# A change to a kernel

A Trainium2 kernel in raw Bass. Each change is traced through the code before it is run; then its result is given, and at the end why.

## The inputs

From the reference program:

~~~python
kernel_name = 'mk_adj_ffn_d1_adj_256_9159a9'
~~~

The reference program's inputs, by name, type and shape:

~~~text
x: float32 [8, 2048, 256]
adj: int32 [2048, 2048]
L0_gnn_W: float32 [256, 256]
L0_gnn_a: float32 [512, 1]
L0_ffn_router_w1: float32 [256, 128]
L0_ffn_router_b1: float32 [128]
L0_ffn_router_w2: float32 [128, 6]
L0_ffn_router_b2: float32 [6]
L0_ffn_expert_w1: float32 [6, 256, 256]
L0_ffn_expert_b1: float32 [6, 256]
L0_ffn_expert_w2: float32 [6, 256, 256]
L0_ffn_expert_b2: float32 [6, 256]
L0_ffn_expert_w3: float32 [6, 256, 256]
L0_ffn_expert_b3: float32 [6, 256]
~~~

## The kernel

This version passes the check below. Parts that the changes do not touch are left out, as marked.

~~~python
from contextlib import ExitStack
import numpy as np
import concourse.bass as bass
from concourse import mybir
ALU = mybir.AluOpType
ACT = mybir.ActivationFunctionType
AX = mybir.AxisListType
RMAX = bass.bass_isa.ReduceOp.max
F32 = mybir.dt.float32
F32R = mybir.dt.float32r
BF16 = mybir.dt.bfloat16
U8 = mybir.dt.uint8
I32 = mybir.dt.int32
U32 = mybir.dt.uint32
P = 128
BATCH, NODES, FEAT = 8, 2048, 256
TOKENS = BATCH * NODES
KF = FEAT // P
TILES = TOKENS // P
BT = NODES // P
GT = 2
GROUPS = TILES // GT
BG = BT // GT
GW = GT * P
EXPERTS, LAYERS, RH = 6, 3, 128
TOPK = 2
ROW = FEAT + 4
C_W2, C_DW, C_TOKEN, C_FIRST = range(FEAT, ROW)
CHUNK = 1024
CU = CHUNK // P
HALF = 512
HU = HALF // P
CHUNKS = TOPK * TOKENS // CHUNK + EXPERTS - 1
STRIDE = TOKENS + CHUNK
# ... lines 35 to 42 stand in the diff
SW = 2 * FEAT + 2
def at_least(eng, sem, value):
    if not (isinstance(value, int) and value <= 0):
        eng.wait_ge(sem, value)
def waits_apart(eng, passed, *waits):
    for sem, v in waits:
        at_least(eng, sem, v)
    eng.sem_inc(passed, 1)
def project_stage(nc, t, A):
    with ExitStack() as ctx:
        def sb(name, shape, dt):
            return ctx.enter_context(nc.sbuf_tensor(name, shape, dt))
        def sem(name):
            return ctx.enter_context(nc.semaphore(name))
# ... lines 57 to 63 left out
        xT_hi = sb("xT_hi", [P, 2, KF, GW], F32R)
        xT_lo = sb("xT_lo", [P, 2, KF, GW], F32R)
# ... lines 66 to 72 left out
        xsum = sb("xsum", [P, GROUPS, KF], F32)
# ... lines 74 to 77 left out
        ones = sb("ones_bf", [P, 2], BF16)
# ... lines 79 to 88 left out
        ps_T = ctx.enter_context(nc.psum_tensor("ps_T", [P, 2, KF, GW], F32))
        ps_h = ctx.enter_context(nc.psum_tensor("ps_h", [P, 2, GT, 512], F32))
        ps_deg = ctx.enter_context(nc.psum_tensor("ps_deg", [P, BT, 2], F32))
        ps_misc = ctx.enter_context(nc.psum_tensor("ps_misc", [P, 512], F32))
# ... lines 93 to 131 left out
        def batches(eng, body):
            body(0)
            with eng.Fori(1, BATCH) as b:
                body(b)
        @block.sync
        def _(sp):
# ... lines 138 to 140 left out
            def batch(b):
                for u in range(BG):
# ... lines 143 to 156 left out
        def _(pool):
            pool.memset(t.ident[:, :], 0.0).then_inc(ident_zero, 1)
            pool.memset(ones[:, :], 1.0).then_inc(consts, 1)
# ... lines 160 to 163 left out
            def batch(b):
                for s in range(2):
# ... lines 166 to 169 left out
                    pool.tensor_copy(t.adj[:, k, :], adj_bf[:, s, :]).then_inc(adj_halves, 1)
# ... lines 171 to 174 left out
        def _(pe):
            def transposes(n, s):
                at_least(pe, xlo_ready, n - 1)
                pe.wait_ge(xn_ready, (n + 1) * GT)
                for k in range(KF):
                    for u in range(GT):
                        last = pe.transpose(ps_T[:, s, k, u * P:(u + 1) * P], xn[:, s, u, k * P:(k + 1) * P],
                                            t.ident[:, :])
                last.then_inc(transposed, 1)
            def project(n, s):
                at_least(pe, scores_copied, n - 1)
                pe.wait_ge(xlo_ready, n + 1)
                for u in range(GT):
                    for i, (l, r) in enumerate([(xT_hi, w_hi), (xT_hi, w_lo), (xT_lo, w_hi)]):
                        for k in range(KF):
                            last = pe.matmul(ps_h[:, s, u, 0:FEAT + 2], l[:, s, k, u * P:(u + 1) * P], r[:, k, :],
                                             start=(i == 0 and k == 0), stop=(i == 2 and k == KF - 1))
                last.then_inc(h_ready, 1)
            def count(b, s):
                k = b * 2 + s
                pe.wait_ge(adj_halves, 2 * k + 1)
                for i in range(BT):
                    last = pe.matmul(ps_deg[:, i, :], adj_bf[:, s, i * P:(i + 1) * P], ones[:, :],
                                     start=(isinstance(b, int) and s == 0 and i == 0), stop=True,
                                     skip_group_check=True)
                last.then_inc(deg_counted, 1)
# ... lines 201 to 214 left out
            for k in range(KF):
                last = pe.matmul(ps_misc[0:BATCH, 0:FEAT], bsum[:, k, :], w[:, k, 0:FEAT],
                                 start=(k == 0), stop=(k == KF - 1))
            last.then_inc(hsum_ready, 1)
# ... lines 219 to 222 left out
        def _(act):
            act.wait_ge(consts, 2)
            def rows(n, s):
                act.wait_ge(meanvar_ready, (n + 1) * GT)
                act.activation(std[:, s, :], meanvar[:, s, :, 1], ACT.Sqrt, bias=eps[:, 0:1]).then_inc(std_ready, 1)
            def split(n, s):
                act.wait_ge(transposed, n + 1)
                at_least(act, h_ready, n - 1)
                for k in range(KF):
                    last = act.activation(xT_hi[:, s, k, :], ps_T[:, s, k, :], ACT.Copy,
                                          accum_out=xsum[:, n, k:k + 1])
                last.then_inc(xhi_ready, 1)
            def save(n, s, n2):
                act.wait_ge(h_ready, n + 1)
                at_least(act, h_saved[s], n2 * 16)
                act.activation(hsb[:, s, :, :], ps_h[:, s, :, 0:FEAT], ACT.Copy).then_inc(h_copied, 1)
# ... lines 239 to 251 left out
            split(GROUPS - 1, 1)
            save(GROUPS - 2, 0, GROUPS // 2 - 1)
            save(GROUPS - 1, 1, GROUPS // 2 - 1)
            act.wait_ge(exp_in, 1)
            act.activation(t.col_neg[:, :], rel[:, :], ACT.Exp, scale=SLOPE).then_inc(exps_ready, 1)
            act.activation(t.col_pos[:, :], relc[:, :], ACT.Exp).then_inc(exps_ready, 1)
            act.wait_ge(exp_in, 2)
            act.activation(t.row_pos[:, :], qc[:, :], ACT.Exp).then_inc(exps_ready, 1)
            act.activation(t.row_neg[:, :], qs[:, :], ACT.Exp).then_inc(exps_ready, 1)
            for s in range(2):
                act.wait_ge(h_saved[s], GROUPS // 2 * 16)
        @block.vector
        def _(dve):
            dve.wait_ge(weights_in, 32)
            for s in range(2):
                for k in range(KF):
                    last = dve.tensor_tensor_reduce(junk[:, s, k, :], w[:, k, 0:FEAT], arow[:, s, :], 1.0, 0.0, ALU.mult,
                                                    ALU.add, w[:, k, FEAT + s:FEAT + s + 1])
                    last.then_inc(wa_ready, 1)
# ... lines 271 to 273 left out
            dve.tensor_tensor(w_lo[:, :, :], w[:, :, :], w_hi[:, :, :].bitcast(F32), ALU.subtract).then_inc(wlo_ready, 1)
            def moments(n, s, n2):
                dve.wait_ge(x_in[s], (n2 + 1) * 16)
                for u in range(GT):
                    dve.bn_stats(stats[:, s, u, :], xin[:, s, u, :]).then_inc(stats_ready, 1)
                waits_apart(dve, stats_passed, (stats_ready, (n + 1) * GT))
                for u in range(GT):
                    dve.bn_aggr(meanvar[:, s, u, :], stats[:, s, u, :]).then_inc(meanvar_ready, 1)
            def normalise(n, s):
                dve.wait_ge(std_ready, n + 1)
                dve.reciprocal(rstd[:, s, :], std[:, s, :]).then_inc(rstd_ready, 1)
                dve.wait_ge(rstd_ready, n + 1)
                at_least(dve, transposed, n - 1)
                for u in range(GT):
                    dve.tensor_scalar(xn[:, s, u, :], xin[:, s, u, :], meanvar[:, s, u, 0:1], rstd[:, s, u:u + 1],
                                      ALU.subtract, ALU.mult).then_inc(xn_ready, 1)
            def split(n, s):
                dve.wait_ge(xhi_ready, n + 1)
                at_least(dve, h_ready, n - 1)
                dve.tensor_tensor(xT_lo[:, s, :, :], ps_T[:, s, :, :], xT_hi[:, s, :, :].bitcast(F32), ALU.subtract
                                  ).then_inc(xlo_ready, 1)
            def batch(b):
                for u in range(BG):
                    n = b * BG + u
                    moments(n, u % 2, b * (BG // 2) + u // 2)
                    if u or not isinstance(b, int):
                        normalise(n - 1, (u + 1) % 2)
                    if u > 1 or not isinstance(b, int):
                        split(n - 2, u % 2)
            batches(dve, batch)
            normalise(GROUPS - 1, 1)
            split(GROUPS - 2, 0)
            split(GROUPS - 1, 1)
            dve.wait_ge(xhi_ready, GROUPS)
            dve.tensor_reduce(bsum[:, :, :], xsum[:, :, :].rearrange("p (b g) k -> p k b g", b=BATCH), AX.X, ALU.add
                              ).then_inc(bsum_ready, 1)
            dve.wait_ge(scores_copied, GROUPS)
            s2 = score[:, :, 1]
            dve.tensor_reduce(mx[:, :], s2.rearrange("p (b t) -> p b t", b=BATCH), AX.X, ALU.max).then_inc(max_part, 1)
            dve.tensor_copy(s1[:, :], score[:, :, 0]).then_inc(s1_ready, 1)
            dve.tensor_scalar(t.neg_s2[:, :], s2, -1.0, None, ALU.mult).then_inc(tail, 1)
            dve.wait_ge(deg_counted, BT)
            dve.tensor_scalar(t.alone[:, :], ps_deg[:, :, 0], 0.0, None, ALU.is_equal).then_inc(tail, 1)
            dve.wait_ge(hsum_ready, 1)
            dve.tensor_scalar(hmean[:, :], ps_misc[0:BATCH, 0:FEAT], 1.0 / NODES, None, ALU.mult).then_inc(hmean_ready, 1)
# ... lines 319 to 322 left out
            peak = mb[:, :].unsqueeze(2).to_broadcast([P, BATCH, BT])
            dve.wait_ge(max_ready, 1)
            dve.tensor_tensor(of_batch(rel), s2.rearrange("p (b t) -> p b t", b=BATCH), peak, ALU.subtract).then_inc(tail, 1)
            dve.tensor_tensor(of_batch(q), score[:, :, 0].rearrange("p (b t) -> p b t", b=BATCH), peak, ALU.add).then_inc(tail, 1)
            dve.wait_ge(tail, 4)
            dve.tensor_scalar(relc[:, :], rel[:, :], CENTER, None, ALU.add).then_inc(exp_in, 1)
            dve.tensor_scalar(qs[:, :], q[:, :], SLOPE, None, ALU.mult).then_inc(tail, 1)
            dve.tensor_scalar(qc[:, :], q[:, :], -CENTER, None, ALU.add).then_inc(tail, 1)
# ... lines 331 to 333 left out
            dve.tensor_tensor(qs[:, :], qs[:, :], top[:, :], ALU.subtract).then_inc(tail, 1)
            dve.wait_ge(tail, 8)
            dve.tensor_tensor(qc[:, :], qc[:, :], top[:, :], ALU.subtract).then_inc(exp_in, 1)
            dve.wait_ge(exps_ready, 2)
            for i, col in enumerate((t.col_pos, t.col_neg)):
                dve.tensor_copy(t.col_parts[:, :, i, 0], col[:, :]).then_inc(tail, 1)
            dve.wait_ge(tail, 10)
            for i, col in enumerate((t.col_pos, t.col_neg)):
                dve.tensor_tensor(t.col_parts[:, :, i, 1], col[:, :], t.col_parts[:, :, i, 0].bitcast(F32),
                                  ALU.subtract).then_inc(tail, 1)
def attend_stage(nc, t, A):
    with ExitStack() as ctx:
        def sb(name, shape, dt):
            return ctx.enter_context(nc.sbuf_tensor(name, shape, dt))
        def sem(name):
            return ctx.enter_context(nc.semaphore(name))
# ... lines 350 to 357 stand in the diff
        xres = sb("xres", [P, 2, GT, FEAT], F32)
        att = sb("att", [P, GT, FEAT + 2], F32)
        expo = sb("expo", [P, GT, FEAT], F32)
        xrow = sb("xrow", [P, 2, GT, ROW], F32)
        xT = sb("xT_router", [P, KF, GW], F32)
        rh = sb("rh", [P, GW], F32)
        wr1 = sb("wr1", [P, KF, RH], F32)
        wr2 = sb("wr2", [P, EXPERTS], F32)
        br1 = sb("br1", [P, 1], F32)
        br2 = sb("br2", [P, EXPERTS], F32)
        eps = sb("eps2", [P, 1], F32)
        tri = sb("tri", [P, P], BF16)
        ones = sb("ones2", [P, P], BF16)
# ... lines 371 to 373 left out
        rden = sb("rden", [P, GT], F32)
# ... lines 375 to 378 left out
        logits = sb("logits", [P, GT, 8], F32)
        best = sb("best", [P, GT, 8], F32)
        bidx = sb("bidx", [P, GT, 8], U32)
        exin = sb("exin", [P, GT, EXPERTS + 1], F32)
        exout = sb("exout", [P, GT, EXPERTS + 1], F32)
# ... lines 384 to 390 stand in the diff
        posf = sb("posf", [P, GT, TOPK], F32)
        pos = sb("pos", [P, 2, GT, TOPK], I32)
        u_pos = [psum(f"u_pos{i}", [P, 512]) for i in range(GT)]
        u_neg = [psum(f"u_neg{i}", [P, 512]) for i in range(GT)]
        ps_xT = psum("ps_xT", [P, KF, GW])
        ps_rh = psum("ps_rh", [P, 512])
        ps_lg = psum("ps_lg", [P, 512])
        ps_rk = psum("ps_rk", [P, 512])
        lg = ps_lg[:, 0:GT * 8].rearrange("p (u e) -> p u e", u=GT)
        rk = ps_rk[:, 0:2 * GT * EXPERTS].rearrange("p (s u e) -> p s u e", s=2, u=GT)
# ... lines 401 to 403 left out
        s1_in = [sem(f"s1_in{i}") for i in range(2)]
# ... lines 405 to 408 left out
        parts_ready = sem("parts_ready")
        lo_ready = sem("lo_ready")
        mp_ready = sem("mp_ready")
        pos_passed = sem("pos_passed")
        adj_ready = sem("adj_ready")
        mm_ready = sem("mm_ready")
        masks_used = sem("masks_used")
        u_ready = sem("u_ready")
        v_ready = sem("v_ready")
        att_ready = sem("att_ready")
        den_ready = sem("den_ready")
        den1_ready = sem("den1_ready")
# ... lines 421 to 427 stand in the diff
        x1_saved = [sem(f"x1_saved{i}") for i in range(2)]
        stats_ready = sem("stats2_ready")
        stats_passed = sem("stats2_passed")
        meanvar_ready = sem("meanvar2_ready")
        std_ready = sem("std2_ready")
        rstd_ready = sem("rstd2_ready")
        xn_ready = sem("xn2_ready")
        xT_ready = sem("xT_ready")
        xT_copied = sem("xT_copied")
        rh_ready = sem("rh_ready")
        rh_copied = sem("rh_copied")
# ... lines 439 to 443 left out
        edif_in = sem("edif_in")
        edif_ready = sem("edif_ready")
        sel_ready = sem("sel_ready")
        rank_ready = sem("rank_ready")
        pos_ready = sem("pos_ready")
        scattered = [sem(f"scattered{i}") for i in range(2)]
# ... lines 450 to 460 stand in the diff
            for n in range(4):
                body(n, n % 2, True)
# ... lines 463 to 469 stand in the diff
                body(n, n % 2, False)
        def runs(n, lag=0):
            return not isinstance(n, int) or lag <= n < GROUPS + lag
        def half(n, s):
            return (n - s) // 2 if isinstance(n, int) else (n - s) // 2
        @block.sync
        def _(sp):
            sp.dma_start(wr1[:, :, :], A["router_w1"].rearrange("(k p) f -> p k f", p=P)).then_inc(small_in, 16)
            sp.dma_start(wr2[:, :], A["router_w2"]).then_inc(small_in, 16)
            sp.dma_start(br1[:, :], A["router_b1"].rearrange("(p one) -> p one", one=1)).then_inc(small_in, 16)
            sp.dma_start(br2[:, :], A["router_b2"].rearrange("(one e) -> one e", one=1).to_broadcast([P, EXPERTS])
                         ).then_inc(small_in, 16)
            def load_h(m):
# ... lines 483 to 489 stand in the diff
                    at_least(sp, mp_ready, (n - 1) * BT)
                    sp.dma_start(s1row[:, s, :], A["s1_rows"][n].to_broadcast([P, GW])).then_inc(s1_in[s], 16)
                    if not isinstance(n, int) or n >= 2:
# ... lines 493 to 499 stand in the diff
                    sp.dma_start(A["x1"][m], xres[:, s, :, :]).then_inc(x1_saved[s], 16)
                if runs(n):
                    if not isinstance(n, int) or n >= 2:
                        sp.wait_ge(x1_saved[s], half(n, s) * 16)
                        sp.wait_ge(xn_ready, (n - 1) * GT)
                    sp.dma_start(xres[:, s, :, :], A["x"][n]).then_inc(xr_in[s], 16)
            pipeline(sp, body)
            for s in range(2):
                sp.wait_ge(x1_saved[s], GROUPS // 2 * 16)
# ... lines 509 to 515 left out
        def _(pool):
            pool.memset(eps[:, :], EPS).then_inc(const_zero, 1)
            pool.memset(ones[:, :], 1.0).then_inc(const_zero, 1)
# ... lines 519 to 523 left out
            pool.iota(xrow[:, 1, :, C_TOKEN], [[P, GT]], base=-GW, channel_multiplier=1,
                      allow_small_or_imprecise_dtypes=True).then_inc(const_zero, 1)
            pool.wait_ge(const_zero, 6)
            pool.affine_select(out=tri[:, :], in_=ones[:, :], compare_op=ALU.is_gt, fill=0.0, base=0,
# ... lines 528 to 537 stand in the diff
                    m = n - 3
                    o = 1 - s
                    waits_apart(pool, pos_passed, (pos_ready, m + 1))
                    for u in range(GT):
                        for k in range(TOPK):
                            pool.indirect_dma_start(
                                A["lists"], bass.IndirectOffsetOnAxis(ap=pos[:, o, u, k:k + 1].bitcast(U32), axis=0),
                                xrow[:, o, u, :], None, bounds_check=LIST_ROWS - 1).then_inc(scattered[o], 16)
            pipeline(pool, body)
            for s in range(2):
                pool.wait_ge(scattered[s], GROUPS // 2 * 16 * GT * TOPK)
# ... lines 549 to 565 stand in the diff
                                             stop=(j == BT - 1), skip_group_check=True)
                    if u == 1:
                        last.then_inc(masks_used, 1)
# ... lines 569 to 577 stand in the diff
                    at_least(pe, xT_copied, m)
                    for k in range(KF):
                        for u in range(GT):
# ... lines 581 to 611 stand in the diff
        @block.scalar
        def _(act):
            act.wait_ge(const_zero, 6)
# ... lines 615 to 622 stand in the diff
                        act.activation(scaled[:, slot, i, 0:FEAT], hin[:, u, :], ACT.Copy,
# ... lines 624 to 678 stand in the diff
            def scale(m):
                dve.wait_ge(hi_ready, (m + 1) * 2 * GT)
                for u in range(GT):
                    slot = (m * GT + u) % SLOTS
                    for i, col in enumerate((t.col_pos, t.col_neg)):
                        dve.scalar_tensor_tensor(scaled[:, slot, i, FEAT + 2:SW], hin[:, u, :],
# ... lines 685 to 707 stand in the diff
                dve.wait_ge(hm_in[s], (half(m, s) + 1) * 16)
                for u in range(GT):
                    dve.scalar_tensor_tensor(att[:, u, 0:FEAT], hmean[:, s, :], t.alone[:, bass.ds(tile + u, 1)],
# ... lines 711 to 730 stand in the diff
                    dve.bn_stats(stats[:, u, :], xres[:, s, u, :]).then_inc(stats_ready, 1)
# ... lines 732 to 740 stand in the diff
                    dve.tensor_scalar(xrow[:, s, u, 0:FEAT], xres[:, s, u, :], meanvar[:, u, 0:1], rstd[:, u:u + 1],
                                      ALU.subtract, ALU.mult).then_inc(xn_ready, 1)
            def step(m, k, ins):
# ... lines 744 to 837 stand in the diff
            dve.memset(hin[:, :, :], 0.0).then_inc(zero_ready, 1)
            dve.wait_ge(route, GROUPS * STEPS)
            dve.tensor_copy(t.ends[:, :], rank[:, 1, 1, 1, :]).then_inc(counts_ready, 1)
def pad_stage(nc, t):
    with ExitStack() as ctx:
# ... lines 843 to 846 left out
        def _(pool):
            pool.memset(t.pad[:, :, :], 0.0).then_inc(pad_zero, 1)
            pool.wait_ge(pad_zero, 1)
            pool.iota(t.pad[:, :, C_TOKEN], [[1, CU]], base=TOKENS, channel_multiplier=CU,
                      allow_small_or_imprecise_dtypes=True).then_inc(pad_ready, 1)
            pool.wait_ge(pad_ready, 1)
def expert_stage(nc, t, A):
    with ExitStack() as ctx:
        def sb(name, shape, dt):
            return ctx.enter_context(nc.sbuf_tensor(name, shape, dt))
        def sem(name):
            return ctx.enter_context(nc.semaphore(name))
        def psum(name, shape):
            return ctx.enter_context(nc.psum_tensor(name, shape, F32))
        M = FEAT // P
# ... lines 862 to 866 left out
        bias = sb("bias", [P, 2, 2, M], F32)
# ... lines 868 to 887 left out
        before = sb("before", [P, CHUNKS], F32)
# ... lines 889 to 926 left out
        def turns(eng, body):
            body(0, 0)
            body(1, 1)
            with eng.Fori(1, CHUNKS // 2) as i:
                body(i * 2, 0)
                body(i * 2 + 1, 1)
            for c in range(CHUNKS // 2 * 2, CHUNKS):
                body(c, c % 2)
        def half(c, s):
            return (c - s) // 2
# ... lines 937 to 981 left out
        def _(pe):
            def turn_x(c, s, h):
                at_least(pe, xlo_ready, c * 2 + h)
                if h == 0:
                    pe.wait_ge(rows_in[s], (half(c, s) + 1) * 16)
                for k in range(KF):
                    for u in range(HU):
                        last = pe.transpose(ps_x[k][:, u * P:(u + 1) * P],
                                            rows[:, s, h * HU + u, k * P:(k + 1) * P], t.ident[:, :])
                last.then_inc(x_turned, 1)
            def product(out, pairs):
                n = len(pairs)
                for i, (l, r) in enumerate(pairs):
                    last = pe.matmul(out, l, r, start=(i == 0), stop=(i == n - 1))
# ... lines 996 to 1031 left out
        def _(act):
            act.wait_ge(biases_in, 48)
            def turn(c, s):
                for h in range(2):
                    act.wait_ge(x_turned, c * 2 + h + 1)
                    at_least(act, out_ready, (c - 1) * CU + (h + 1) * HU)
                    for k in range(KF):
                        act.activation(act_hi[h][:, k, :], ps_x[k][:, :], ACT.Copy).then_inc(xhi_ready, 1)
# ... lines 1040 to 1057 left out
        def _(dve):
# ... lines 1059 to 1085 left out
            for n in range(EXPERTS * LAYERS):
# ... lines 1087 to 1090 left out
                dve.tensor_tensor(all_lo[:, e, l, :, :], raw[n % 2][:, :, :], all_hi[:, e, l, :, :].bitcast(F32),
                                  ALU.subtract).then_inc(wlo_ready, 1)
# ... lines 1093 to 1095 left out
            def turn(c, s):
                e = dve.value_load(owner_i[0:1, bass.ds(c, 1)], min_val=0, max_val=EXPERTS - 1)
                at_least(dve, out_ready, (c - 1) * CU)
                dve.tensor_copy(cur_hi[:, s, :, :, :], all_hi[:, bass.ds(e, 1), :, :, :].squeeze(1).bitcast(F32)).then_inc(cur_ready, 1)
                dve.tensor_copy(cur_lo[:, s, :, :, :], all_lo[:, bass.ds(e, 1), :, :, :].squeeze(1).bitcast(F32)).then_inc(cur_ready, 1)
                at_least(dve, relu_ready, (c - 1) * ZC)
                dve.tensor_copy(bias[:, s, :, :], bias_all[:, :, bass.ds(e, 1), :].squeeze(2)).then_inc(bias_ready, 1)
                for h in range(2):
                    for k in range(KF):
                        dve.wait_ge(xhi_ready, (c * 2 + h) * KF + k + 1)
                        last = dve.tensor_tensor(act_lo[h][:, k, :], ps_x[k][:, :], act_hi[h][:, k, :].bitcast(F32),
                                                 ALU.subtract)
                    last.then_inc(xlo_ready, 1)
# ... lines 1109 to 1137 left out
        def sb(name, shape, dt):
            return ctx.enter_context(nc.sbuf_tensor(name, shape, dt))
# ... lines 1140 to 1197 left out
~~~

## The check

Each version is built for the chip and then run in the instruction-level simulator with its race detector on. The run must end, and the outputs must be finite and agree with the reference within bounds. A version can fail by a data race, a semaphore race, a deadlock, NaN or inf, wrong values, a read of memory that it has not written, or a refusal by the build. The simulator fills memory that was never written with NaN and refuses most reads of bytes that still belong to an earlier tile.

## Change 1, to the kernel above

~~~diff
--- before.py
+++ after.py
@@ -35,8 +35,10 @@
 IDLE = EXPERTS * STRIDE
 LIST_ROWS = IDLE + CHUNK
 OUT_ROWS = TOKENS + CHUNK
-SLOTS = 2 * BT
-RING = 8
+CH = 4
+NC = BT // CH
+SLOTS = 2 * BT - CH
+AHEAD = BG - 1
 CENTER = 60.0
 SLOPE = 0.2
 EPS = 1e-5
@@ -350,8 +352,8 @@
         def psum(name, shape):
             return ctx.enter_context(nc.psum_tensor(name, shape, F32))
         scaled = sb("scaled", [P, SLOTS, 2, SW], F32R)
-        mask_pos = sb("mask_pos", [P, RING, GW], F32R)
-        mask_neg = sb("mask_neg", [P, RING, GW], F32R)
+        mask_pos = sb("mask_pos", [P, BT, GW], F32R)
+        mask_neg = sb("mask_neg", [P, BT, GW], F32R)
         s1row = sb("s1row", [P, 2, GW], F32)
         hmean = sb("hmean_all", [P, 2, FEAT], F32)
         hin = sb("hin", [P, GT, FEAT], F32)
@@ -384,7 +386,7 @@
         idxf = sb("idxf", [P, GT, TOPK], F32)
         chosen = sb("chosen", [P, GT, TOPK, EXPERTS], F32)
         sel = sb("sel", [P, GT, EXPERTS], BF16)
-        psumw = sb("psumw", [P, 4, GT], F32)
+        prob = sb("prob", [P, 4, GT], F32)
         edif = sb("edif", [P, GT], F32)
         rank = sb("rank", [P, 2, GT, 2, EXPERTS], F32)
         place = sb("place", [P, GT, TOPK, EXPERTS], F32)
@@ -421,7 +423,6 @@
         rden_ready = sem("rden_ready")
         mean_added = sem("mean_added")
         expo_ready = sem("expo_ready")
-        elu_neg = sem("elu_neg")
         elu_pos = sem("elu_pos")
         elu_ready = sem("elu_ready")
         x1_ready = sem("x1_ready")
@@ -450,11 +451,8 @@
         counts_ready = sem("counts_ready")
         zero_ready = sem("zero_ready")
         zero_saved = sem("zero_saved")
-        CH = 4
-        NC = BT // CH
-        PAIR = 2
         (R_LOGITS, R_BEST0, R_BEST1, R_IDX0, R_IDX1, R_DIF, R_IDXF, R_CHOSEN, R_SUM, R_RSUM, R_ONE, R_W1, R_W2,
-         R_DW, R_TOK, R_FIRST, R_RANK0, R_RANK1, R_PLACE, R_POSF) = range(1, 21)
+         R_RANK0, R_DW, R_RANK1, R_TOK, R_FIRST, R_PLACE, R_POSF) = range(1, 21)
         STEPS = 20
         block = ctx.enter_context(nc.Block())
         def pipeline(eng, body, start=0):
@@ -463,7 +461,9 @@
             with eng.Fori(2, (GROUPS - BG) // 2) as i:
                 for s in range(2):
                     body(i * 2 + s, s, True)
-            with eng.Fori((GROUPS - BG) // 2, GROUPS // 2) as i:
+            body(GROUPS - BG, 0, True)
+            body(GROUPS - BG + 1, 1, False)
+            with eng.Fori((GROUPS - BG) // 2 + 1, GROUPS // 2) as i:
                 for s in range(2):
                     body(i * 2 + s, s, False)
             for n in range(GROUPS, GROUPS + 3):
@@ -483,7 +483,7 @@
                 at_least(sp, lo_ready, m * 2 * GT)
                 sp.dma_start(hin[:, :, :], A["h"][m]).then_inc(h_in, 16)
             load_h(0)
-            with sp.Fori(1, BG) as m:
+            with sp.Fori(1, AHEAD) as m:
                 load_h(m)
             def body(n, s, ahead):
                 if runs(n):
@@ -493,7 +493,7 @@
                         sp.wait_ge(mean_added, (n - 1) * GT)
                     sp.dma_start(hmean[:, s, :], A["hmean_rows"][n // BG].to_broadcast([P, FEAT])).then_inc(hm_in[s], 16)
                     if ahead:
-                        load_h(n + BG)
+                        load_h(n + AHEAD)
                 if runs(n, 2):
                     m = n - 2
                     sp.wait_ge(x1_ready, m + 1)
@@ -528,10 +528,10 @@
                                pattern=[[1, P]], channel_multiplier=-1).then_inc(const_ready, 1)
             def body(n, s, ahead):
                 if runs(n):
-                    for j in range(0, BT, PAIR):
-                        r = slice(j % RING, j % RING + PAIR)
-                        pool.wait_ge(adj_ready, n * NC + j // CH + 1)
-                        pool.wait_ge(mp_ready, n * BT + j + PAIR)
+                    for c in range(NC):
+                        r = slice(c * CH, (c + 1) * CH)
+                        pool.wait_ge(adj_ready, n * NC + c + 1)
+                        pool.wait_ge(mp_ready, n * BT + (c + 1) * CH)
                         pool.tensor_tensor(mask_neg[:, r, :], mask_neg[:, r, :].bitcast(F32),
                                            mask_pos[:, r, :].bitcast(F32), ALU.subtract).then_inc(mm_ready, 1)
                 if runs(n, 3):
@@ -549,17 +549,20 @@
         @block.tensor
         def _(pe):
             def attend(n, c):
+                pe.wait_ge(mm_ready, n * NC + c + 1)
+                if c == 0:
+                    pe.wait_ge(parts_ready, n // BG * BG + AHEAD)
+                    pe.wait_ge(lo_ready, (n // BG * BG + AHEAD) * 2 * GT)
+                if c == NC - 1:
+                    pe.wait_ge(parts_ready, (n // BG + 1) * BG)
+                    pe.wait_ge(lo_ready, (n // BG + 1) * BG * 2 * GT)
                 for u in range(GT):
-                    if u == 0:
-                        pe.wait_ge(mm_ready, (n * BT + (c + 1) * CH) // PAIR)
-                        if c == 0:
-                            pe.wait_ge(lo_ready, (n // BG + 1) * BG * 2 * GT)
                     if c == 0:
                         at_least(pe, att_ready, (n - 1) * GT + u + 1)
                     for j in range(c * CH, (c + 1) * CH):
-                        slot = (n // BG % 2) * BT + j
+                        slot = (n // BG * BT + c * CH) % SLOTS + j % CH
                         for i, (mask, acc) in enumerate(((mask_pos, u_pos[u]), (mask_neg, u_neg[u]))):
-                            st = mask[:, j % RING, u * P:(u + 1) * P]
+                            st = mask[:, j, u * P:(u + 1) * P]
                             pe.matmul(acc[:, 0:FEAT + 2], st, scaled[:, slot, i, 0:FEAT + 2], start=(j == 0), stop=False,
                                       skip_group_check=True)
                             last = pe.matmul(acc[:, 0:FEAT], st, scaled[:, slot, i, FEAT + 2:SW], start=False,
@@ -569,9 +572,6 @@
                     if u == 0 and c == NC - 1:
                         last.then_inc(u_ready, 1)
             def body(n, s, ahead):
-                if runs(n):
-                    attend(n, 0)
-                    attend(n, 1)
                 if runs(n, 2):
                     m = n - 2
                     pe.wait_ge(xn_ready, (m + 1) * GT)
@@ -581,31 +581,32 @@
                             last = pe.transpose(ps_xT[:, k, u * P:(u + 1) * P], xrow[:, s, u, k * P:(k + 1) * P],
                                                 t.ident[:, :])
                     last.then_inc(xT_ready, 1)
+                if runs(n, 3):
+                    pe.wait_ge(sel_ready, n - 3 + 1)
+                    for i, w in enumerate((tri, ones)):
+                        last = pe.matmul(ps_rk[:, i * GT * EXPERTS:(i + 1) * GT * EXPERTS], w[:, :],
+                                         sel[:, :, :], start=(i == 0), stop=True, skip_group_check=True)
+                    last.then_inc(rank_ready, 1)
                 if runs(n):
-                    attend(n, 2)
+                    attend(n, 0)
                 if runs(n, 2):
                     pe.wait_ge(xT_copied, m + 1)
                     at_least(pe, rh_copied, m)
                     for k in range(KF):
                         last = pe.matmul(ps_rh[:, 0:GW], wr1[:, k, :], xT[:, k, :], start=(k == 0), stop=(k == KF - 1))
                     last.then_inc(rh_ready, 1)
-                if runs(n, 3):
-                    m = n - 3
-                    pe.wait_ge(sel_ready, m + 1)
-                    for i, w in enumerate((tri, ones)):
-                        last = pe.matmul(ps_rk[:, i * GT * EXPERTS:(i + 1) * GT * EXPERTS], w[:, :],
-                                         sel[:, :, :], start=(i == 0), stop=True, skip_group_check=True)
-                    last.then_inc(rank_ready, 1)
                 if runs(n):
-                    attend(n, 3)
+                    attend(n, 1)
                 if runs(n, 2):
-                    m = n - 2
                     pe.wait_ge(rh_copied, m + 1)
                     at_least(pe, route, (m - 1) * STEPS + R_LOGITS)
                     for u in range(GT):
                         last = pe.matmul(lg[:, u, 0:EXPERTS], rh[:, u * P:(u + 1) * P], wr2[:, :], start=(u == 0),
                                          stop=True, skip_group_check=True)
                     last.then_inc(logits_ready, 1)
+                if runs(n):
+                    attend(n, 2)
+                    attend(n, 3)
             pe.wait_ge(small_in, 64)
             pe.wait_ge(const_ready, 1)
             pipeline(pe, body)
@@ -615,8 +616,6 @@
             act.wait_ge(small_in, 64)
             def scale(m):
                 act.wait_ge(h_in, (m + 1) * 16)
-                if not isinstance(m, int):
-                    pass
                 for u in range(GT):
                     slot = (m * GT + u) % SLOTS
                     for i, col in enumerate((t.col_pos, t.col_neg)):
@@ -624,55 +623,59 @@
                                        scale=col[:, bass.ds(m * GT + u, 1)]).then_inc(hi_ready, 1)
                 act.activation(scaled[:, bass.ds(m * GT % SLOTS, GT), :, FEAT:FEAT + 2],
                                t.col_parts[:, bass.ds(m * GT, GT), :, :].bitcast(F32), ACT.Copy).then_inc(parts_ready, 1)
-            with act.Fori(0, BG) as m:
+            with act.Fori(0, AHEAD) as m:
                 scale(m)
             def spread(n, c):
-                at_least(act, masks_used, n * NC + c - 1)
-                r = slice(c * CH % RING, c * CH % RING + CH)
-                act.activation(mask_neg[:, r, :], t.adj[:, c * CH:(c + 1) * CH, bass.ds((n % BG) * GW, GW)], ACT.Copy
+                at_least(act, masks_used, (n - 1) * NC + c + 1)
+                act.activation(mask_neg[:, c * CH:(c + 1) * CH, :],
+                               t.adj[:, c * CH:(c + 1) * CH, bass.ds((n % BG) * GW, GW)], ACT.Copy
                                ).then_inc(adj_ready, 1)
             def body(n, s, ahead):
                 if runs(n):
                     spread(n, 0)
-                if runs(n, 1):
-                    m = n - 1
-                    for u in range(GT):
-                        act.wait_ge(u_ready if u == 0 else masks_used, m + 1 if u == 0 else (m + 1) * NC)
-                        if u == 0:
-                            at_least(act, elu_ready, m)
-                        act.activation(att[:, u, :], u_pos[u][:, 0:FEAT + 2], ACT.Copy,
-                                       scale=t.row_pos[:, bass.ds(m * GT + u, 1)]).then_inc(v_ready, 1)
-                if runs(n):
                     spread(n, 1)
                 if runs(n, 3):
                     act.wait_ge(exin_ready, n - 3 + 1)
                     act.activation(exout[:, :, :], exin[:, :, :], ACT.Exp).then_inc(exout_ready, 1)
-                if runs(n) and ahead:
-                    if not isinstance(n, int) or n >= BG:
-                        act.wait_ge(masks_used, (n // BG) * BG * NC)
-                    scale(n + BG)
+                if runs(n):
+                    spread(n, 2)
+                if runs(n, 3):
+                    act.wait_ge(edif_in, n - 3 + 1)
+                    act.activation(edif[:, :], prob[:, 2, :], ACT.Exp).then_inc(edif_ready, 1)
+                if runs(n, 1):
+                    m = n - 1
+                    for u in range(GT):
+                        if u == 0:
+                            act.wait_ge(u_ready, m + 1)
+                            at_least(act, elu_ready, m)
+                        else:
+                            act.wait_ge(masks_used, (m + 1) * NC)
+                        act.activation(att[:, u, :], u_pos[u][:, 0:FEAT + 2], ACT.Copy,
+                                       scale=t.row_pos[:, bass.ds(m * GT + u, 1)]).then_inc(v_ready, 1)
+                if runs(n):
+                    spread(n, 3)
+                if runs(n, 2):
+                    act.wait_ge(xT_ready, n - 2 + 1)
+                    act.activation(xT[:, :, :], ps_xT[:, :, :], ACT.Copy).then_inc(xT_copied, 1)
                 if runs(n, 1):
                     act.wait_ge(rden_ready, m + 1)
                     act.wait_ge(mean_added, (m + 1) * GT)
                     for u in range(GT):
                         act.activation(expo[:, u, :], att[:, u, 0:FEAT], ACT.Exp, scale=rden[:, u:u + 1]
                                        ).then_inc(expo_ready, 1)
-                if runs(n, 3):
-                    act.wait_ge(edif_in, n - 3 + 1)
-                    act.activation(edif[:, :], psumw[:, 2, :], ACT.Exp).then_inc(edif_ready, 1)
-                if runs(n):
-                    spread(n, 2)
+                    act.wait_ge(expo_ready, (m + 1) * GT)
+                    for u in range(GT):
+                        act.activation(att[:, u, 0:FEAT], att[:, u, 0:FEAT], ACT.Relu, scale=rden[:, u:u + 1]
+                                       ).then_inc(elu_pos, 1)
                 if runs(n, 2):
-                    m = n - 2
+                    act.wait_ge(rh_ready, n - 2 + 1)
+                    act.activation(rh[:, :], ps_rh[:, 0:GW], ACT.Relu, bias=br1[:, 0:1]).then_inc(rh_copied, 1)
+                if runs(n) and ahead:
+                    act.wait_ge(masks_used, n * NC + 1)
+                    scale(n + AHEAD)
+                if runs(n, 1):
                     act.wait_ge(meanvar_ready, (m + 1) * GT)
                     act.activation(std[:, :], meanvar[:, :, 1], ACT.Sqrt, bias=eps[:, 0:1]).then_inc(std_ready, 1)
-                    act.wait_ge(xT_ready, m + 1)
-                    act.activation(xT[:, :, :], ps_xT[:, :, :], ACT.Copy).then_inc(xT_copied, 1)
-                if runs(n):
-                    spread(n, 3)
-                if runs(n, 2):
-                    act.wait_ge(rh_ready, m + 1)
-                    act.activation(rh[:, :], ps_rh[:, 0:GW], ACT.Relu, bias=br1[:, 0:1]).then_inc(rh_copied, 1)
             pipeline(act, body)
         @block.vector
         def _(dve):
@@ -685,23 +688,26 @@
                                                  col[:, bass.ds(m * GT + u, 1)],
                                                  scaled[:, slot, i, 0:FEAT].bitcast(F32), ALU.mult, ALU.subtract
                                                  ).then_inc(lo_ready, 1)
-            with dve.Fori(0, BG) as m:
+            with dve.Fori(0, AHEAD) as m:
                 scale(m)
-            def masks(n, s, c):
-                b = n // BG
-                if c == 0:
-                    dve.wait_ge(s1_in[s], (half(n, s) + 1) * 16)
-                at_least(dve, masks_used, n * NC + c - 1)
-                for j in range(c * CH, (c + 1) * CH):
-                    dve.scalar_tensor_tensor(mask_pos[:, j % RING, :], s1row[:, s, :],
-                                             t.neg_s2[:, bass.ds(b * BT + j, 1)],
+            def masks_of(n, s):
+                def mask(j):
+                    if not runs(n):
+                        return
+                    if j == 0:
+                        dve.wait_ge(s1_in[s], (half(n, s) + 1) * 16)
+                    if j % CH == 0:
+                        at_least(dve, masks_used, (n - 1) * NC + j // CH + 1)
+                    dve.scalar_tensor_tensor(mask_pos[:, j, :], s1row[:, s, :],
+                                             t.neg_s2[:, bass.ds(n // BG * BT + j, 1)],
                                              t.adj[:, j, bass.ds((n % BG) * GW, GW)], ALU.is_gt, ALU.mult
                                              ).then_inc(mp_ready, 1)
+                return mask
             def take_out(m, s, u):
                 dve.wait_ge(v_ready, m * GT + u + 1)
                 dve.scalar_tensor_tensor(att[:, u, :], u_neg[u][:, 0:FEAT + 2], t.row_neg[:, bass.ds(m * GT + u, 1)],
                                          att[:, u, :], ALU.mult, ALU.add).then_inc(att_ready, 1)
-            def finish_a(m, s):
+            def finish_a(m, s, mask):
                 tile = (m % BG) * GT
                 dve.wait_ge(att_ready, (m + 1) * GT)
                 dve.tensor_tensor(den[:, :], att[:, :, FEAT], att[:, :, FEAT + 1], ALU.add).then_inc(den_ready, 1)
@@ -711,20 +717,19 @@
                                              att[:, u, 0:FEAT], ALU.mult, ALU.add).then_inc(mean_added, 1)
                 dve.wait_ge(den_ready, m + 1)
                 dve.tensor_tensor(den1[:, :], den[:, :], t.alone[:, bass.ds(tile, GT)], ALU.add).then_inc(den1_ready, 1)
+                mask(12)
                 dve.wait_ge(den1_ready, m + 1)
                 dve.reciprocal(rden[:, :], den1[:, :]).then_inc(rden_ready, 1)
-            def finish_b(m, s):
+            def elu(m):
                 dve.wait_ge(expo_ready, (m + 1) * GT)
-                dve.tensor_scalar(expo[:, :, :], expo[:, :, :], 1.0, -1.0, ALU.min, ALU.add).then_inc(elu_neg, 1)
-                for u in range(GT):
-                    dve.tensor_scalar(att[:, u, 0:FEAT], att[:, u, 0:FEAT], rden[:, u:u + 1], 0.0, ALU.mult, ALU.max
-                                      ).then_inc(elu_pos, 1)
-                dve.wait_ge(elu_neg, m + 1)
                 dve.wait_ge(elu_pos, (m + 1) * GT)
-                dve.tensor_tensor(expo[:, :, :], expo[:, :, :], att[:, :, 0:FEAT], ALU.add).then_inc(elu_ready, 1)
+                dve.scalar_tensor_tensor(expo[:, :, :], expo[:, :, :], 1.0, att[:, :, 0:FEAT], ALU.min, ALU.add
+                                         ).then_inc(elu_ready, 1)
+            def residual(m, s):
                 dve.wait_ge(elu_ready, m + 1)
                 dve.wait_ge(xr_in[s], (half(m, s) + 1) * 16)
-                dve.tensor_tensor(xres[:, s, :, :], xres[:, s, :, :], expo[:, :, :], ALU.add).then_inc(x1_ready, 1)
+                dve.scalar_tensor_tensor(xres[:, s, :, :], expo[:, :, :], -1.0, xres[:, s, :, :], ALU.add, ALU.add
+                                         ).then_inc(x1_ready, 1)
             def moments(m, s):
                 dve.wait_ge(x1_ready, m + 1)
                 for u in range(GT):
@@ -732,9 +737,10 @@
                 waits_apart(dve, stats_passed, (stats_ready, (m + 1) * GT))
                 for u in range(GT):
                     dve.bn_aggr(meanvar[:, u, :], stats[:, u, :]).then_inc(meanvar_ready, 1)
-            def normalise(m, s):
+            def normalise(m, s, mask):
                 dve.wait_ge(std_ready, m + 1)
                 dve.reciprocal(rstd[:, :], std[:, :]).then_inc(rstd_ready, 1)
+                mask(8)
                 dve.wait_ge(rstd_ready, m + 1)
                 at_least(dve, scattered[s], half(m, s) * 16 * GT * TOPK)
                 for u in range(GT):
@@ -744,94 +750,115 @@
                 ins.then_inc(route, 1)
             def need(m, k):
                 dve.wait_ge(route, m * STEPS + k)
-            def choose(m, s):
+            def choose(m, s, mask):
                 dve.wait_ge(logits_ready, m + 1)
                 step(m, R_LOGITS, dve.tensor_tensor(
                     logits[:, :, 0:EXPERTS], lg[:, :, 0:EXPERTS],
                     br2[:, :].unsqueeze(1).to_broadcast([P, GT, EXPERTS]), ALU.add))
+                mask(0)
                 waits_apart(dve, route_passed, (route, m * STEPS + R_LOGITS))
                 for u in range(GT):
                     step(m, R_BEST0 + u, dve.max(best[:, u, :], logits[:, u, :]))
+                mask(1)
                 waits_apart(dve, route_passed, (route, m * STEPS + R_BEST1))
                 for u in range(GT):
                     step(m, R_IDX0 + u, dve.max_index(bidx[:, u, :], best[:, u, :], logits[:, u, :]))
                 step(m, R_DIF, dve.tensor_tensor(exin[:, :, 0:EXPERTS], logits[:, :, 0:EXPERTS],
                                                  best[:, :, 0:1].to_broadcast([P, GT, EXPERTS]), ALU.subtract))
+                mask(2)
                 dve.wait_ge(route, m * STEPS + R_DIF)
                 dve.tensor_tensor(exin[:, :, EXPERTS], best[:, :, 1], best[:, :, 0], ALU.subtract
                                   ).then_inc(exin_ready, 1)
                 step(m, R_IDXF, dve.tensor_copy(idxf[:, :, :], bidx[:, :, 0:TOPK]))
+                mask(3)
                 need(m, R_IDXF)
                 step(m, R_CHOSEN, dve.tensor_tensor(
                     chosen[:, :, :, :], idxf[:, :, :].unsqueeze(3).to_broadcast([P, GT, TOPK, EXPERTS]),
                     iota_e[:, :].unsqueeze(1).unsqueeze(1).to_broadcast([P, GT, TOPK, EXPERTS]), ALU.is_equal))
+                mask(4)
                 need(m, R_CHOSEN)
                 dve.tensor_tensor(sel[:, :, :], chosen[:, :, 0, :], chosen[:, :, 1, :], ALU.add).then_inc(sel_ready, 1)
-            def weigh(m, s):
+                mask(5)
+                mask(6)
+            def weigh(m, s, mask):
                 dve.wait_ge(exout_ready, m + 1)
-                step(m, R_SUM, dve.tensor_reduce(psumw[:, 0, :], exout[:, :, 0:EXPERTS], AX.X, ALU.add))
+                step(m, R_SUM, dve.tensor_reduce(prob[:, 0, :], exout[:, :, 0:EXPERTS], AX.X, ALU.add))
+                mask(7)
                 need(m, R_SUM)
-                step(m, R_RSUM, dve.reciprocal(psumw[:, 1, :], psumw[:, 0, :]))
+                step(m, R_RSUM, dve.reciprocal(prob[:, 1, :], prob[:, 0, :]))
                 need(m, R_RSUM)
-                dve.scalar_tensor_tensor(psumw[:, 2, :], exout[:, :, EXPERTS], -1.0, psumw[:, 1, :], ALU.add, ALU.mult
+                dve.scalar_tensor_tensor(prob[:, 2, :], exout[:, :, EXPERTS], -1.0, prob[:, 1, :], ALU.add, ALU.mult
                                          ).then_inc(edif_in, 1)
-            def place_rows(m, s):
+            def pair_weights(m, s, mask):
                 dve.wait_ge(edif_ready, m + 1)
-                step(m, R_ONE, dve.tensor_scalar(psumw[:, 0, :], edif[:, :], 1.0, None, ALU.add))
+                step(m, R_ONE, dve.tensor_scalar(prob[:, 0, :], edif[:, :], 1.0, None, ALU.add))
+                mask(13)
                 need(m, R_ONE)
-                step(m, R_W1, dve.reciprocal(psumw[:, 3, :], psumw[:, 0, :]))
+                step(m, R_W1, dve.reciprocal(prob[:, 3, :], prob[:, 0, :]))
+                mask(14)
                 need(m, R_W1)
-                step(m, R_W2, dve.tensor_tensor(xrow[:, s, :, C_W2], edif[:, :], psumw[:, 3, :], ALU.mult))
-                need(m, R_W2)
-                step(m, R_DW, dve.tensor_tensor(xrow[:, s, :, C_DW], psumw[:, 3, :], xrow[:, s, :, C_W2], ALU.subtract))
-                step(m, R_TOK, dve.tensor_scalar(xrow[:, s, :, C_TOKEN], xrow[:, 1 - s, :, C_TOKEN], float(GW), None,
-                                                 ALU.add))
-                step(m, R_FIRST, dve.tensor_copy(xrow[:, s, :, C_FIRST], idxf[:, :, 0]))
+                step(m, R_W2, dve.tensor_tensor(xrow[:, s, :, C_W2], edif[:, :], prob[:, 3, :], ALU.mult))
                 dve.wait_ge(rank_ready, m + 1)
                 step(m, R_RANK0, dve.tensor_tensor(
                     rank[:, s, 0, :, :], rk[:, :, 0, :],
                     rank[:, 1 - s, 1, 1, :].unsqueeze(1).to_broadcast([P, 2, EXPERTS]), ALU.add))
+                mask(15)
                 need(m, R_RANK0)
+                step(m, R_DW, dve.tensor_tensor(xrow[:, s, :, C_DW], prob[:, 3, :], xrow[:, s, :, C_W2], ALU.subtract))
                 step(m, R_RANK1, dve.tensor_tensor(
                     rank[:, s, 1, :, :], rk[:, :, 1, :],
                     rank[:, s, 0, 1, :].unsqueeze(1).to_broadcast([P, 2, EXPERTS]), ALU.add))
+                step(m, R_TOK, dve.tensor_scalar(xrow[:, s, :, C_TOKEN], xrow[:, 1 - s, :, C_TOKEN], float(GW), None,
+                                                 ALU.add))
+                step(m, R_FIRST, dve.tensor_copy(xrow[:, s, :, C_FIRST], idxf[:, :, 0]))
                 need(m, R_RANK1)
                 step(m, R_PLACE, dve.tensor_tensor(
                     place[:, :, :, :], chosen[:, :, :, :],
                     rank[:, s, :, 0, :].unsqueeze(2).to_broadcast([P, GT, TOPK, EXPERTS]), ALU.mult))
+            def position(m, s):
                 need(m, R_PLACE)
                 step(m, R_POSF, dve.tensor_reduce(posf[:, :, :], place[:, :, :, :], AX.X, ALU.add))
+            def place_rows(m, s):
                 need(m, R_POSF)
                 dve.tensor_copy(pos[:, s, :, :], posf[:, :, :]).then_inc(pos_ready, 1)
             def body(n, s, ahead):
                 o = 1 - s
-                if runs(n):
-                    masks(n, s, 0)
+                mask = masks_of(n, s)
+                if runs(n, 3):
+                    choose(n - 3, o, mask)
+                    weigh(n - 3, o, mask)
+                else:
+                    for j in range(0, 8):
+                        mask(j)
+                if runs(n, 2):
+                    normalise(n - 2, s, mask)
+                else:
+                    mask(8)
+                for j in range(9, 12):
+                    mask(j)
                 if runs(n, 1):
                     for u in range(GT):
                         take_out(n - 1, o, u)
-                if runs(n):
-                    masks(n, s, 1)
+                    finish_a(n - 1, o, mask)
+                else:
+                    mask(12)
                 if runs(n, 3):
-                    choose(n - 3, o)
+                    pair_weights(n - 3, o, mask)
+                else:
+                    for j in range(13, BT):
+                        mask(j)
                 if runs(n, 1):
-                    finish_a(n - 1, o)
-                if runs(n, 2):
-                    moments(n - 2, s)
+                    elu(n - 1)
                 if runs(n, 3):
-                    weigh(n - 3, o)
-                if runs(n):
-                    masks(n, s, 2)
-                if runs(n, 2):
-                    normalise(n - 2, s)
-                if runs(n) and ahead:
-                    scale(n + BG)
-                if runs(n):
-                    masks(n, s, 3)
+                    position(n - 3, o)
+                if runs(n, 1):
+                    residual(n - 1, o)
                 if runs(n, 3):
                     place_rows(n - 3, o)
+                if runs(n) and ahead:
+                    scale(n + AHEAD)
                 if runs(n, 1):
-                    finish_b(n - 1, o)
+                    moments(n - 1, o)
             dve.wait_ge(small_in, 64)
             dve.wait_ge(const_ready, 1)
             pipeline(dve, body)
~~~

### Trace

1. Hunks in order.
 - Constants: `RING` goes; `CH`, `NC` become global; `SLOTS` 32→28; `AHEAD = 7`.
 - `mask_pos`, `mask_neg` hold 16 tiles instead of 8.
 - `psumw` becomes `prob`; `elu_neg` goes; the `R_*` order changes.
 - `pipeline`: 56 and 57 are peeled.
 - Sync: h is loaded 7 ahead.
 - Pool: subtraction in chunks of 4, one `mm_ready` each.
 - PE: new waits and slot formula, new stage order.
 - ScalarE: new waits in `spread` and `scale`, Relu half of the ELU, reordered body.
 - VectorE: masks interleaved one at a time, `elu`/`residual` split, moments moved into the body one earlier.

2. Space. One `scaled` slot is 2·514·4 = 4112 bytes; four fewer save 16448. The masks grow by 2·8·256·4 = 16384. The net is 64 bytes less.

3. Trip counts. Bodies 0..3, Fori 2..27 (n = 4..55) and 56 are ahead; 57, 58..63 and the tail are not. `scale(n + 7)` for n = 0..56 gives m = 7..63, and the preamble gives 0..6. Each m occurs once.

4. Do writer and reader agree on slots? The writer uses `(m*GT+u) % 28`, the reader `(n // BG * BT + c*CH) % 28 + j % CH`. Batch 1, c = 3 gives 28 % 28 = 0, so tiles 28..31 sit in slots 0..3; the writer puts m = 14, 15 in 0..3. Since 28 is a multiple of 4 and of 2, neither a chunk nor a pair wraps. Equal.

5. Is a slot overwritten while in use? ScalarE waits `masks_used >= n*NC + 1`, then writes tiles 2n+14, 2n+15 over 2n-14, 2n-13. At n = 7 those are tiles 0, 1, last read in chunk 0 of group 7, and the wait is 29, exactly that chunk. At n = 8 they are tiles 2, 3 of batch 0, finished by 28. At n = 14 (r = 6) they are tiles 14, 15 of batch 0, finished long before. The VectorE half follows `hi_ready`, so it inherits the wait.

6. Are slots written before PE reads them? Chunk 0 waits `parts_ready` 8b+7 and `lo_ready` 4(8b+7), covering tiles 0..13 of the batch. Chunks 0..2 need tiles 0..11; chunk 3 needs 12..15 and waits for 8(b+1). At n = 0 chunk 3 needs `scale(7)`, whose ScalarE part waits `masks_used >= 1`, which chunk 0 gives. No cycle.

7. Mask buffers. VectorE at j = 0, 4, 8, 12 and `spread` wait `(n-1)*NC + c + 1`, the last reader of that chunk. The Pool read of `mask_pos` precedes PE through `mm_ready`. Pool waits `mp_ready >= n*16 + 4(c+1)`; masks come in order 0..6 in choose, 7 in weigh, 8 in normalise, 9..11, 12 in finish_a, 13..15 in pair_weights. The else branches fill the same numbers for n < 3, and `runs(n)` silences them past 63. Sixteen increments per group.

8. Does the new order deadlock in a middle body n? VectorE's choose(n-3) needs logits issued by PE in body n-1. weigh needs `exout`, which ScalarE issues after `spread(n,1)`, waiting only on PE body n-1. normalise(n-2) needs Sqrt from the end of ScalarE body n-1. PE then transposes n-2 and does rank n-3, before pair_weights wants it. ScalarE's edif waits weigh, already past; its `att` for n-1 waits `u_ready >= n` from PE body n-1; take_out follows. PE `attend(n,0)` waits `att_ready` from take_out and `mm_ready` from mask 3, both before VectorE's scale. ScalarE's scale then sees `masks_used`. Every edge points back.

9. Sync. `load_h(n+7)` waits `lo_ready >= 4(n+7)`, scale(n+6) of the previous body. `xres` for n waits `xn_ready >= 2(n-1)`, normalise(n-2) in VectorE body n, which needs no later load. The `x1` save before it waits residual(n-2), in body n-1. No cycle.

10. ELU. ScalarE writes `expo`, waits `expo_ready`, then overwrites `att` by Relu(att·rden). VectorE waits both semaphores and forms min(expo,1)+att; `residual` adds -1 and `xres`. The algebra is the old one. Next `att` write waits `elu_ready`. Is the next `expo` write ordered after `residual` reads? VectorE waited `x1_ready` in moments before producing the next `rden_ready`; ordered. Rewriting `rden` follows `elu_pos`, so Relu has read it. The operands are SBUF, legal for both engines.

11. bn_aggr(n-1) overwrites `meanvar` after normalise(n-2) on the same engine, behind the `stats_ready` wait in moments, whose increments come after normalise(n-2), and after Sqrt(n-2), since normalise waited `std_ready`. Sqrt(n-1) rewrites `std` after moments(n-1), and VectorE had waited `rstd_ready` for n-2 before that. Closed.

12. Route counter. Issue order is ONE 11, W1 12, W2 13, RANK0 14, DW 15, RANK1 16, TOK 17, FIRST 18, PLACE 19, POSF 20, matching the range. `need(R_RANK0)` covers W2 for DW. `need(R_RANK1)` is issued after TOK and FIRST, but all increments are by VectorE, whose queue the Trainium skill gives as strict FIFO, and RANK1 is the sixteenth. `prob[0]`, `edif`, `exout`, `chosen`, `sel` are rewritten only after waits on their readers.

13. PSUM. Bank counts stay 2+2+1+1+1+1 = 8. `ps_rk` is rewritten after `sel_ready` of n-3, behind RANK1 of n-4, already waited. `ps_lg` waits R_LOGITS of the previous group; `ps_rh` waits `rh_copied`. `u_pos[u]`, `u_neg[u]` wait `att_ready` per u. The Trainium skill asks for semaphores by bank, and these are.

14. Variables: ScalarE's `m` stays n-1 and PE's n-2 in every later use, and the same condition guards definition and use. The remainder by 28 on a loop register is new, since 32 was a power of two; no printed line refuses it.

15. The riskiest access is the slot reuse at r = 7, closed by `masks_used, n * NC + 1`. The remaining doubt is how the builder lowers the remainder. The forecast is a pass.

Verdict before the run: it passes the check (chance of passing: 82 in 100).

### Result

The version passed the check.

## Why change 1 passed

A near version failed with a data race:

~~~text
RaceCondition: Single-core race (core 0)
READ(scaled) without proper synchronization with prior op WRITE(scaled) which is Activation instruction #432, but this READ is only synchronized with Activation instructions through #431.
Prior Instruction I-4758 : ACT Activation out=[dt.float32r@scaled_set+14648:[[28784, 128], [514, 4], [1, 2]]] in=[dt.float32@col_parts_set+56:[[512, 128], [1, 8]], 0, 1, 0] func=ActivationFunctionType.Copy  update:S[parts_ready]++1
[cut]
~~~

From that version to this one:

~~~diff
--- before.py
+++ after.py
@@ -552,6 +552,8 @@
                 pe.wait_ge(mm_ready, n * NC + c + 1)
                 if c == 0:
+                    pe.wait_ge(parts_ready, n // BG * BG + AHEAD)
                     pe.wait_ge(lo_ready, (n // BG * BG + AHEAD) * 2 * GT)
                 if c == NC - 1:
+                    pe.wait_ge(parts_ready, (n // BG + 1) * BG)
                     pe.wait_ge(lo_ready, (n // BG + 1) * BG * 2 * GT)
                 for u in range(GT):
~~~

The easiest place to break is the two columns `FEAT:FEAT + 2` of each `scaled` slot. `scale` on ScalarE writes the main columns with `hi_ready`, then a separate Copy writes `FEAT:FEAT + 2` with `parts_ready`. VectorE waits for `hi_ready` only, so `lo_ready` does not vouch for that Copy, yet PE reads `scaled[:, slot, i, 0:FEAT + 2]`.

Before the change, `act.Fori(0, BG)` ran all eight scales before `spread(0, 0)`, so `adj_ready` and then `mm_ready` carried the order to PE. Now `scale(n + AHEAD)` stands after `spread(n, 3)`. At the first group of a batch, chunk 3 needs the newest pair, and no mask semaphore that this chunk waits for follows its Copy. `pe.wait_ge(parts_ready, (n // BG + 1) * BG)` closes this.

The near version lacks both `parts_ready` waits. Its message fits: `col_parts` offset 56 is 7·8, so m = 7. `scaled` offset 14648 is 28·514 + 256, slot 14, in chunk 3 of batch 0. The read was synchronized through #431, the write is #432. The reading matmul is not named; likely it is `attend(0, 3)`. The rule, that a semaphore vouches only for what precedes its increment, comes from the code and the message. The `c == 0` wait repeats an order that `adj_ready` and `mm_ready` already give (not run alone).

On a chip. No chip run of this version is shown, and a pass in the simulator leaves that open.

The trace in hindsight. Step 6 decided it: it has chunk 3 wait for 8(b+1) scales, which the code asks of `parts_ready` as well as `lo_ready`. It did not say that `lo_ready` alone leaves the Copy uncovered, and step 15 named slot reuse as the riskiest access instead.

Step 5 is false in "finished by 28": tiles 2, 3 of batch 0 are last read in chunk 0 of group 7, the 29th `masks_used` increment. The wait at n = 8 is 33, so the step's conclusion holds.

The pass settles the doubt of steps 14 and 15: the builder took the remainder by 28.

To carry over. When a change moves a producer's stage later on its queue, check for each column range of the buffer which semaphore the consumer waits on, and whether that increment comes after the last write of that range.
